# A change to a kernel

A Trainium2 kernel in Tile for eight cores. Each change is traced through the code before it is run; then its result is given, and at the end why.

## The inputs

From the reference program:

~~~python
kernel_name = 'mk_seq_preln_d2_jaxref_r8_a04901'
~~~

The reference program's inputs, by name, type and shape, before any split over the cores:

~~~text
L0_attn_x: bfloat16 [4, 512, 256]
L0_attn_W_q: bfloat16 [256, 256]
L0_attn_W_k: bfloat16 [256, 256]
L0_attn_W_v: bfloat16 [256, 256]
L0_attn_W_o: bfloat16 [256, 256]
L0_ffn_Wr: bfloat16 [256, 12]
L0_ffn_br: bfloat16 [12]
L0_ffn_w1: bfloat16 [12, 256, 640]
L0_ffn_b1: bfloat16 [12, 640]
L0_ffn_w2: bfloat16 [12, 640, 256]
L0_ffn_b2: bfloat16 [12, 256]
L0_ffn_Wp1: bfloat16 [256, 128]
L0_ffn_bp1: bfloat16 [128]
L0_ffn_Wp2: bfloat16 [128, 1]
L0_ffn_bp2: bfloat16 [1]
L1_attn_kv_k: bfloat16 [32, 128, 256]
L1_attn_kv_v: bfloat16 [32, 128, 256]
L1_attn_Wq: bfloat16 [256, 256]
L1_attn_Wo: bfloat16 [256, 256]
L1_ffn_gate_w: bfloat16 [8, 256]
L1_ffn_w_gate: bfloat16 [8, 256, 176]
L1_ffn_w_up: bfloat16 [8, 256, 176]
L1_ffn_w_down: bfloat16 [8, 176, 256]
L1_ffn_shgate_w: bfloat16 [256]
L1_ffn_shw_gate: bfloat16 [256, 352]
L1_ffn_shw_up: bfloat16 [256, 352]
L1_ffn_shw_down: bfloat16 [352, 256]
~~~

## The kernel

This version passes the check below. Parts that the changes do not touch are left out, as marked.

~~~python
import numpy as np
import concourse.bass as bass
import concourse.tile as tile
from concourse import mybir
from concourse.masks import make_identity
from contextlib import ExitStack
BF = mybir.dt.bfloat16
HF = mybir.dt.float16
F32 = mybir.dt.float32
I32 = mybir.dt.int32
ACT = mybir.ActivationFunctionType
OP = mybir.AluOpType
AX = mybir.AxisListType
GROUP = [list(range(8))]
NH = 1760
NT = 14
def input_shard_spec():
    return {"L0_attn_x": ("core_a", None, None)}
def kernel(tc, ins, outs):
    nc = tc.nc
    PE, V, A, G = nc.tensor, nc.vector, nc.scalar, nc.gpsimd
    ins = {k: v[tuple(slice(None) for _ in v.shape)] for k, v in ins.items()}
    x = ins["L0_attn_x"]
    out = outs[0][:, :, :]
    with ExitStack() as es:
        pf = es.enter_context(tc.psum_pool(name="pf", bufs=1))
        F = lambda s, d, n: pf.tile(s, d, name=n, tag="f", bufs=1)
# ... lines 28 to 32 left out
        sp = es2.enter_context(tc.sbuf_pool(name="a0", bufs=1))
# ... lines 34 to 36 left out
        xb = early.tile([128, 4, 2, 256], BF, name="xb")
# ... lines 38 to 41 left out
        def load(name, shape, src, eng=nc.sync, dtype=BF, pool=None):
            t = (pool or wp).tile(shape, dtype, name=name)
            eng.dma_start(out=t[:], in_=src)
            return t
# ... lines 46 to 50 left out
        kf = ins["L1_attn_kv_k"].rearrange("n b d -> (n b) d").rearrange("(p t) d -> p t d", t=32)
        vf = ins["L1_attn_kv_v"].rearrange("n b d -> (n b) d").rearrange("(p t) d -> p t d", t=32)
        kraw, vraw, w1, w2, bulk = [None] * 8, [None] * 8, [None] * 12, [None] * 12, []
        SYNC = mybir.DependencyInfo(mybir.DependencyClass.Sync, mybir.DependencyReason.DATA)
        def big(out_, in_):
            d = nc.sync.dma_start(out=out_, in_=in_)
            if len(bulk) >= 3:
                tc.add_manual_dep(d.ins, bulk[-3].ins.name, SYNC)
            if held:
                tc.add_manual_dep(d.ins, held.pop().ins.name, SYNC)
            bulk.append(d)
        held = []
        def hold(inst):
            held[:] = [inst]
        def load_kv(dst, src, c):
            t = kvp.tile([128, 4, 256], BF, name="kv", tag="kv", bufs=8)
            big(t[:], src[:, c * 4:(c + 1) * 4, :])
            dst[c] = t
        def load_w(e):
            w1[e] = wp.tile([128, 2, 640], BF, name=f"w1_{e}")
            big(w1[e][:], kt2(ins["L0_ffn_w1"][e]))
            w2[e] = wp.tile([128, 5, 256], BF, name=f"w2_{e}")
            big(w2[e][:], ins["L0_ffn_w2"][e].rearrange("(t p) h -> p t h", p=128))
        wr = load("wr", [128, 2, 12], kt2(ins["L0_ffn_Wr"]), nc.scalar)
        br = load("br", [1, 12], ins["L0_ffn_br"].rearrange("(o e) -> o e", o=1), nc.scalar)
        b1 = load("b1", [60, 128], ins["L0_ffn_b1"].rearrange("e (t p) -> (e t) p", p=128), nc.scalar)
        for c in range(4):
            load_kv(kraw, kf, c)
        for e in range(5):
            load_w(e)
        for c in range(4, 8):
            load_kv(kraw, kf, c)
        for e in range(5, 8):
            load_w(e)
        b2 = load("b2", [12, 256], ins["L0_ffn_b2"])
        wp1 = load("wp1", [128, 2, 128], kt2(ins["L0_ffn_Wp1"]))
        bp1 = load("bp1", [1, 128], ins["L0_ffn_bp1"].rearrange("(o p) -> o p", o=1))
        wp2 = load("wp2", [1, 128], ins["L0_ffn_Wp2"].rearrange("p o -> o p"))
        bp2 = load("bp2", [1, 1], ins["L0_ffn_bp2"].rearrange("(p o) -> p o", o=1))
        wq1 = load("wq1", [128, 2, 256], kt2(ins["L1_attn_Wq"]), pool=early)
        wo1 = load("wo1", [128, 2, 256], kt2(ins["L1_attn_Wo"]), pool=early)
        gw = load("gw", [8, 256], ins["L1_ffn_gate_w"], pool=early)
        shg = load("shg", [1, 256], ins["L1_ffn_shgate_w"].rearrange("(o d) -> o d", o=1), pool=early)
        idf = const.tile([128, 128], F32, name="idf")
        make_identity(nc, idf[:])
        idb = const.tile([128, 128], BF, name="idb")
        G.tensor_copy(idb[:], idf[:])
        idh = const.tile([128, 128], HF, name="idh")
        idi = G.tensor_copy(idh[:], idf[:])
        onesf = const.tile([128, 128], F32, name="onesf")
        V.memset(onesf[:], 1.0)
        epst = const.tile([128, 1], F32, name="epst")
        V.memset(epst[:], 1e-5)
        parm = const.tile([128, 2], F32, name="parm")
        V.reduce_sum(parm[:], idf[:].rearrange("p (a b d) -> p b a d", b=2, d=16), axis=AX.XY)
        sel9f = const.tile([9, NT * 128], BF, name="sel9f")
        vp = wp.tile([128, 32, 16, 32], BF, name="vp")
# ... lines 108 to 115 left out
        def rstd(var, n, pool, nm):
            ln = pool.tile([128, n, 1], F32, name=f"ln{nm}")
            A.activation(ln[:], var, ACT.Ln, bias=epst[:])
            rs = pool.tile([128, n, 1], F32, name=f"rs{nm}")
            ex = A.activation(rs[:], ln[:], ACT.Exp, scale=-0.5)
            return rs, ex
        def ln_stats(xs, pool, nm):
            n = len(xs)
            mv = pool.tile([128, n, 2], F32, name=f"mv{nm}")
            for i, xx in enumerate(xs):
                st = pool.tile([128, 6], F32, name=f"st{nm}{i}")
                V.bn_stats(st[:], xx)
                V.bn_aggr(mv[:, i, :], st[:])
            return mv
        def ln_apply(xs, outs_, mv, pool, nm, act_from=99):
            n = len(xs)
            rs, ex = rstd(mv[:, :, 1:2], n, pool, nm)
            if act_from < n:
                nb = pool.tile([128, n, 1], F32, name=f"nb{nm}")
                V.scalar_tensor_tensor(nb[:], mv[:, :, 0:1], -1.0, rs[:], OP.mult, OP.mult)
            for i, xx in enumerate(xs):
                if i < act_from:
                    V.tensor_scalar(outs_[i], xx, mv[:, i, 0:1], rs[:, i, :], OP.subtract, OP.mult)
                else:
                    A.activation(outs_[i], xx, ACT.Identity, bias=nb[:, i, :], scale=rs[:, i, :])
            return ex
        kT1 = act.tile([128, 2, 4096], BF, name="kT1")
        vbase = nc.vector.snap((nc.vector.partition_id() // 4) * 4)
        x1 = act.tile([128, 2, 256], F32, name="x1")
        x2 = act.tile([128, 2, 256], F32, name="x2")
        acc = act.tile([128, 2, 256], F32, name="acc")
        xTb = act.tile([128, 2, 2, 128], HF, name="xTb")
        mwf = act.tile([128, 2, 12], F32, name="mwf")
        mwT = act.tile([12, 2, 128], HF, name="mwT")
        qe = act.tile([128, 2, 2, 2, 128], HF, name="qe")
        b1T = act.tile([128, 60], F32, name="b1T")
        wqT = act.tile([128, 2, 256], BF, name="wqT")
        woT = act.tile([128, 2, 256], BF, name="woT")
        g9 = act.tile([128, 2, 9], F32, name="g9")
        wp1f = act.tile([128, 2, 128], F32, name="wp1f")
        on = act.tile([128, 2, 256], HF, name="on")
        def moe(g, ph, py, on_act):
            def relu(hr, t, src, e):
                bb = b1T[:, e * 5 + t:e * 5 + t + 1]
                if on_act and t < 4:
                    A.activation(hr[:, t, :], src, ACT.Relu, bias=bb)
                else:
                    V.tensor_scalar(hr[:, t, :], src, bb, 0.0, OP.add, OP.max)
            def up(dst, e, t):
                for k in range(2):
                    PE.matmul(dst, w1[e][:, k, t * 128:(t + 1) * 128], xTb[:, g, k, :], start=(k == 0), stop=(k == 1))
            def scale_add(src, e):
                if e == 0:
                    V.tensor_scalar(acc[:, g, :], src, mwf[:, g, e:e + 1], None, OP.mult)
                else:
                    V.scalar_tensor_tensor(acc[:, g, :], src, mwf[:, g, e:e + 1], acc[:, g, :], OP.mult, OP.add)
            prev = None
            for e in range(13):
                if e < 12:
                    hr = act.tile([128, 5, 128], HF, name="hr", tag="hr", bufs=12)
                    hp = ph([128, 4, 128], F32, "hp")
                    for t in range(4):
                        up(hp[:, t, :], e, t)
                    yield
                    for t in range(4):
                        relu(hr, t, hp[:, t, :], e)
                    yield
                yp = py([128, 512], F32, "yp")
                if e < 12:
                    up(yp[:, 256:384], e, 4)
                if prev is not None:
                    for t in range(5):
                        PE.matmul(yp[:, 0:256], prev[:, t, :], w2[e - 1][:, t, :], start=(t == 0), stop=(t == 4))
                if e == 12:
                    PE.matmul(yp[:, 256:512], mwT[:, g, :], b2[:], start=True, stop=True)
                yield
                if e < 12:
                    relu(hr, 4, yp[:, 256:384], e)
                if prev is not None:
                    scale_add(yp[:, 0:256], e - 1)
                if e == 12:
                    V.tensor_add(acc[:, g, :], yp[:, 256:512], acc[:, g, :])
                prev = hr
                yield
        gate_mm = []
        def gate_q(g, pt_, sp, idle):
            pT = pt_([128, 2], F32, "pT")
            for k in range(2):
                PE.matmul(pT[:, k:k + 1], acc[:, g, k * 128:(k + 1) * 128], onesf[:, 0:1], start=True, stop=True)
            yield
            pTs = sp.tile([128, 2], F32, name=f"pTs{g}")
            V.tensor_scalar(pTs[:], pT[:], 1.0 / 512.0, None, OP.mult)
            yield
            z1 = pt_([1, 128], F32, "z1")
            for k in range(2):
                PE.matmul(z1[:], pTs[:, k:k + 1], wp1f[:, k, :], start=(k == 0), stop=(k == 1))
            yield
            zm = sp.tile([1, 128], F32, name=f"zm{g}")
            V.scalar_tensor_tensor(zm[:], bp1[:], 0.25, z1[:], OP.mult, OP.add)
            yield
            zall = sp.tile([1, 8, 128], F32, name="zall", tag="zall", bufs=1)
            with tc.collective(replica_groups=GROUP, shared_outs=[zall[:]], sems=1) as cc:
                (recv,) = cc.sems
                cc.remote_dma_broadcast_einops(zall[:], zm[:], remote_sem=recv, repeat="R p f -> S p R f")
                cc.wait_inc(recv, 16, acquire=[zall[:]])
            xs = sp.tile([128, 256], F32, name=f"xs{g}")
            V.tensor_add(xs[:], acc[:, g, :], x1[:, g, :])
            thr = sp.tile([1, 1], F32, name=f"thr{g}")
            V.tensor_scalar(thr[:], bp2[:], -1.0, float(np.log(7.0 / 3.0)), OP.mult, OP.add)
            for _ in range(idle):
                yield
            zs = sp.tile([1, 128], F32, name=f"zs{g}")
            V.reduce_sum(zs[:], zall[:, bass.ds(vbase, 4), :].rearrange("p r f -> p f r"), axis=AX.X)
            z2 = sp.tile([1, 1], F32, name=f"z2{g}")
            V.scalar_tensor_tensor(zs[:], zs[:], 0.0, wp2[:], OP.max, OP.mult, accum_out=z2[:])
            V.tensor_scalar(z2[:], z2[:], thr[:], -0.8, OP.is_gt, OP.mult)
            yield
            gp = pt_([128, 1], F32, "gp")
            gate_mm.append(PE.matmul(gp[:], onesf[0:1, :], z2[:], start=True, stop=True))
            yield
            V.scalar_tensor_tensor(x2[:, g, :], acc[:, g, :], gp[:], xs[:], OP.mult, OP.add)
            mv = ln_stats([x2[:, g, :]], sp, f"c{g}")
            yield
            yield
            xn2 = sp.tile([128, 256], HF, name=f"xn2{g}")
            ln_apply([x2[:, g, :]], [xn2[:]], mv, sp, f"c{g}")
            yield
            tp = pt_([128, 2, 128], HF, "tpx")
            for k in range(2):
                PE.transpose(tp[:, k, :], xn2[:, k * 128:(k + 1) * 128], idh[:])
            yield
            xT2 = sp.tile([128, 2, 128], HF, name=f"xT2{g}")
            V.tensor_copy(xT2[:], tp[:])
            yield
            qp = pt_([128, 2, 128], F32, "qp")
            for hf in range(2):
                for k in range(2):
                    PE.matmul(qp[:, hf, :], wqT[:, k, hf * 128:(hf + 1) * 128], xT2[:, k, :], start=(k == 0), stop=(k == 1))
            yield
            V.tensor_scalar(qe[:, g, :, 0, :], qp[:], parm[:, 0:1], None, OP.mult)
            if g == 0:
                A.activation(qe[:, g, :, 1, :], qp[:], ACT.Copy, scale=parm[:, 1:2])
            else:
                V.tensor_scalar(qe[:, g, :, 1, :], qp[:], parm[:, 1:2], None, OP.mult)
            yield
        def ffn(g, ph, sp, tail):
            tp = ph([128, 2, 128], HF, "tpo")
            for k in range(2):
                PE.transpose(tp[:, k, :], on[:, g, k * 128:(k + 1) * 128], idh[:])
            yield
            onT = sp.tile([128, 2, 128], HF, name="onT")
            V.tensor_copy(onT[:], tp[:])
            yield
            xp = ph([128, 256], F32, "xp")
            for k in range(2):
                PE.matmul(xp[:], onT[:, k, :], woT[:, k, :], start=(k == 0), stop=(k == 1))
            yield
            x3 = sp.tile([128, 256], F32, name="x3")
# ... lines 274 to 276 left out
            yield
            xn3 = sp.tile([128, 256], F32, name="xn3")
            ex = ln_apply([x3[:]], [xn3[:]], mv, sp, "d")
            if tail:
                with tc.issue_after(ex.ins):
                    A.preload_act_table_set("exp_and_others")
            yield
            tp = ph([128, 2, 128], F32, "tpf")
            for k in range(2):
                PE.transpose(tp[:, k, :], xn3[:, k * 128:(k + 1) * 128], idf[:])
            yield
            xTb3 = sp.tile([128, 2, 128], HF, name="xTb3")
            xTf = sp.tile([128, 2, 128], F32, name="xTf")
            V.tensor_copy(xTf[:], tp[:])
            V.tensor_copy(xTb3[:], tp[:])
            yield
            lp = ph([128, 9], F32, "lp")
            for k in range(2):
                PE.matmul(lp[:], xTf[:, k, :], g9[:, k, :], start=(k == 0), stop=(k == 1))
            yield
            lg = sp.tile([128, 9], F32, name="lg")
            V.tensor_copy(lg[:], lp[:])
            m8 = sp.tile([128, 8], F32, name="m8")
            V.max(m8[:], lg[:, 0:8])
            nm = sp.tile([128, 1], F32, name="nm")
            V.tensor_scalar(nm[:], m8[:, 0:1], -1.0, None, OP.mult)
            cf = sp.tile([128, 8], F32, name="cf")
            V.tensor_scalar(cf[:], lg[:, 0:8], m8[:, 1:2], None, OP.is_ge)
            yield
            yield
            ex = sp.tile([128, 8], F32, name="ex")
            A.activation(ex[:], lg[:, 0:8], ACT.Exp, bias=nm[:])
            sg = sp.tile([128, 1], F32, name="sg")
            A.activation(sg[:], lg[:, 8:9], ACT.Tanh, scale=0.5)
            s2 = sp.tile([128, 1], F32, name="s2")
            V.scalar_tensor_tensor(cf[:], ex[:], 1.0, cf[:], OP.mult, OP.mult, accum_out=s2[:])
            V.reciprocal(s2[:], s2[:])
            cmb = sp.tile([128, 9], HF, name="cmb")
            V.tensor_scalar(cmb[:, 0:8], cf[:], s2[:], 0.5, OP.mult, OP.mult)
            V.tensor_scalar(cmb[:, 8:9], sg[:], 0.25, 0.25, OP.mult, OP.add)
            yield
            ctp = ph([9, 128], HF, "ctp")
            PE.transpose(ctp[:], cmb[:], idh[:])
            yield
            cT = sp.tile([9, 128], HF, name="cT")
            V.tensor_copy(cT[:], ctp[:])
            yield
            cbs = sp.tile([128, NT, 128], HF, name="cbs")
            for c in range(4):
                n = min(4, NT - c * 4)
                cb = ph([128, n, 128], F32, "cb")
                for i in range(n):
                    PE.matmul(cb[:, i, :], sel9f[:, (c * 4 + i) * 128:(c * 4 + i + 1) * 128], cT[:], start=True, stop=True)
                yield
                if tail:
                    A.copy(cbs[:, c * 4:c * 4 + n, :], cb[:])
                else:
                    V.tensor_copy(cbs[:, c * 4:c * 4 + n, :], cb[:])
                yield
            h3 = sp.tile([128, NT, 128], HF, name="h3")
            for tt in range(7):
                gu = ph([128, 2, 2, 128], F32, "gu")
                rs = [128 if 2 * tt + i < 13 else 96 for i in range(2)]
                for i in range(2):
                    t = 2 * tt + i
                    cs = slice(t * 128, t * 128 + rs[i])
                    for k in range(2):
                        PE.matmul(gu[0:rs[i], 0, i, :], wg[:, k, cs], xTb3[:, k, :], start=(k == 0), stop=(k == 1))
                    for k in range(2):
                        PE.matmul(gu[0:rs[i], 1, i, :], wu[:, k, cs], xTb3[:, k, :], start=(k == 0), stop=(k == 1))
                yield
                parts = [(0, 2, 128)] if rs[1] == 128 else [(0, 1, 128), (1, 2, 96)]
                for a, b, r in parts:
                    sl = slice(2 * tt + a, 2 * tt + b)
                    th_ = sp.tile([128, 2, 128], HF, name="th", tag="th", bufs=3)
                    A.activation(th_[0:r, a:b, :], gu[0:r, 0, a:b, :], ACT.Tanh, scale=0.5)
                    h1 = sp.tile([128, 2, 128], HF, name="h1", tag="h1", bufs=3)
                    V.scalar_tensor_tensor(h1[0:r, a:b, :], th_[0:r, a:b, :], 1.0, gu[0:r, 0, a:b, :], OP.add, OP.mult)
                    V.tensor_mul(h3[0:r, sl, :], h1[0:r, a:b, :], gu[0:r, 1, a:b, :])
                    V.tensor_mul(h3[0:r, sl, :], h3[0:r, sl, :], cbs[0:r, sl, :])
                yield
            yo = ph([128, 256], F32, "yo")
            for t in range(NT):
                r = 128 if t < 13 else 96
                PE.matmul(yo[:], h3[0:r, t, :], wd[0:r, t, :], start=(t == 0), stop=(t == NT - 1))
                if t in (4, 9):
                    yield
                    yield
            yield
            x4 = sp.tile([128, 256], BF, name="x4")
            V.tensor_add(x4[:], yo[:], x3[:])
            ev = sp.tile([128, 8, 256], BF, name="ev")
            with tc.collective(replica_groups=GROUP, shared_outs=[ev[:]], sems=1) as cc:
                (recv,) = cc.sems
                cc.remote_dma_broadcast_einops(ev[:], x4[:], remote_sem=recv, repeat="R p f -> S p R f")
                cc.wait_inc(recv, 16, acquire=[ev[:]])
            ov = out.rearrange("(a b) (c p) d -> b p a c d", b=2, p=128)
            for a in range(2):
                nc.sync.dma_start(out=ov[g, :, a], in_=ev[:, a * 4:(a + 1) * 4, :])
            yield
        with tc.psum_pool(name="pre", bufs=1) as ps:
            T = lambda shape, dt, name: ps.tile(shape, dt, name=name, tag="t", bufs=2)
            M = lambda shape, dt, name: ps.tile(shape, dt, name=name, tag="m", bufs=3)
            K = lambda shape, dt, name: ps.tile(shape, dt, name=name, tag="k", bufs=2)
            xn = sp.tile([128, 2, 4, 256], HF, name="xn")
# ... lines 382 to 386 left out
            for nm, w in (("q", wq), ("k", wk), ("v", wv)):
# ... lines 388 to 391 left out
                wT[nm] = sp.tile([128, 2, 256], BF, name=f"w{nm}T")
                A.copy(wT[nm][:], tp[:])
            wa = sp.tile([128, 2, 256], HF, name="wa")
            wvo = sp.tile([128, 2, 256], HF, name="wvo")
# ... lines 396 to 401 left out
            wrf = sp.tile([128, 2, 12], F32, name="wrf")
            brf = sp.tile([1, 12], F32, name="brf")
            brb = sp.tile([128, 12], F32, name="brb")
            st = sp.tile([128, 2, 24], F32, name="stt")
            def ktrans(c):
                for k in range(2):
                    ktp = K([128, 512], BF, "ktp")
                    for j in range(4):
                        PE.transpose(ktp[:, j * 128:(j + 1) * 128], kraw[c][:, j, k * 128:(k + 1) * 128], idb[:])
                    if k == 0 or c < 4:
                        A.copy(kT1[:, k, c * 512:(c + 1) * 512], ktp[:])
                    else:
                        V.tensor_copy(kT1[:, k, c * 512:(c + 1) * 512], ktp[:])
            def l0(g):
                xnT = sp.tile([128, 2, 512], HF, name=f"xnT{g}")
# ... lines 417 to 427 left out
                q2 = sp.tile([128, 2, 128], HF, name=f"q2{g}")
# ... lines 429 to 433 left out
                nmx = sp.tile([128, 1], F32, name=f"nmx{g}")
                V.reduce_max(nmx[:], s[:], axis=AX.X)
                V.tensor_scalar(nmx[:], nmx[:], -1.0 / 16.0, None, OP.mult)
                p0 = sp.tile([128, 4, 128], HF, name=f"p0{g}")
                zz = sp.tile([128, 1], F32, name=f"zz{g}")
                A.activation(p0[:].rearrange("p j t -> p (j t)"), s[:], ACT.Exp, bias=nmx[:], scale=1.0 / 16.0, accum_out=zz[:])
                rz = sp.tile([128, 1], F32, name=f"rz{g}")
# ... lines 441 to 445 left out
                pT0 = sp.tile([128, 4, 128], HF, name=f"pT0{g}")
# ... lines 447 to 452 left out
                oxs = sp.tile([128, 2, 128], HF, name=f"oxs{g}")
# ... lines 454 to 460 left out
                xn1 = sp.tile([128, 256], F32, name=f"xn1{g}")
# ... lines 462 to 466 left out
                xTf = sp.tile([128, 2, 128], F32, name=f"xTf0{g}")
# ... lines 468 to 473 left out
                lg = sp.tile([128, 12], F32, name=f"lg0{g}")
                V.tensor_add(lg[:], lp[:], brb[:])
                m8 = sp.tile([128, 8], F32, name=f"m80{g}")
                V.max(m8[:], lg[:])
                nm = sp.tile([128, 1], F32, name=f"nm0{g}")
                V.tensor_scalar(nm[:], m8[:, 0:1], -1.0, None, OP.mult)
                ex = sp.tile([128, 12], F32, name=f"ex0{g}")
                z = sp.tile([128, 1], F32, name=f"z0{g}")
                A.activation(ex[:], lg[:], ACT.Exp, bias=nm[:], accum_out=z[:])
                V.tensor_scalar(st[:, g, 12:24], lg[:], m8[:, 2:3], None, OP.is_ge)
                rz2 = sp.tile([128, 1], F32, name=f"rz2{g}")
                V.reciprocal(rz2[:], z[:])
                V.tensor_scalar(ex[:], ex[:], -1.0, None, OP.add)
                sl = sp.tile([128, 12], F32, name=f"sl0{g}")
                A.activation(sl[:], ex[:], ACT.Exp, scale=rz2[:])
                s3 = sp.tile([128, 1], F32, name=f"s3{g}")
# ... lines 490 to 497 left out
            while live:
                for g in list(live):
                    if g == 1 and step < 1:
                        continue
                    try:
                        next(gens[g])
                    except StopIteration:
                        live.remove(g)
                if step == 0:
                    V.tensor_copy(wrf[:], wr[:])
                    V.tensor_copy(brf[:], br[:])
                    bp_ = T([128, 12], F32, "brp")
                    PE.matmul(bp_[:], onesf[0:1, :], brf[:], start=True, stop=True)
                    V.tensor_copy(brb[:], bp_[:])
                if step == 2:
                    btp = T([128, 60], BF, "btp")
                    PE.transpose(btp[:], b1[:], idb[0:60, 0:60])
                    V.tensor_copy(b1T[:], btp[:])
                if step in (2, 4, 6, 7):
                    ktrans((2, 4, 6, 7).index(step))
                step += 1
            V.tensor_copy(wp1f[:], wp1[:])
            sps = T([1, 24], F32, "sps")
            for g in range(2):
                PE.matmul(sps[:], onesf[:, 0:1], st[:, g, :], start=(g == 0), stop=(g == 1))
            mine = sp.tile([1, 24], F32, name="mine")
            every = sp.tile([1, 8, 24], F32, name="every")
            V.tensor_copy(mine[:], sps[:])
            with tc.collective(replica_groups=GROUP, shared_outs=[every[:]], sems=1) as cc:
                (recv,) = cc.sems
                cc.remote_dma_broadcast_einops(every[:], mine[:], remote_sem=recv, repeat="R p f -> S p R f")
                cc.wait_inc(recv, 16, acquire=[every[:]])
            wps = T([128, 24], F32, "wps")
            for r in range(8):
                got = PE.matmul(wps[:], onesf[0:1, :], every[:, r, :], start=(r == 0), stop=(r == 7))
            hold(got)
            for e in range(8, 12):
                load_w(e)
            for c in range(4):
                load_kv(vraw, vf, c)
            web = sp.tile([128, 12], F32, name="web")
            V.tensor_scalar(web[:], wps[:, 12:24], 1.0, None, OP.max)
            V.reciprocal(web[:], web[:])
            V.tensor_mul(web[:], web[:], wps[:, 0:12])
            for g in range(2):
                V.tensor_mul(mwf[:, g, :], st[:, g, 12:24], web[:])
            def vcopy(c):
                G.tensor_copy(vp[:, c * 4:(c + 1) * 4, :, 0:16], vraw[c][:].rearrange("p t (h d) -> p t h d", d=16))
            def prep():
                mtp = T([12, 2, 128], F32, "mtp")
                for g in range(2):
                    PE.transpose(mtp[:, g, :], mwf[:, g, :], idf[:])
                V.tensor_copy(mwT[:], mtp[:])
                yield
                for c in range(4):
                    vcopy(c)
                for dst, w in ((wqT, wq1), (woT, wo1)):
                    tp = T([128, 2, 256], BF, "tpw1")
                    for jt in range(2):
                        for it in range(2):
                            PE.transpose(tp[:, it, jt * 128:(jt + 1) * 128], w[:, jt, it * 128:(it + 1) * 128], idb[:])
                    V.tensor_copy(dst[:], tp[:])
                    yield
                tp = T([128, 2, 10], BF, "tp9")
                for k in range(2):
                    PE.transpose(tp[:, k, 0:8], gw[:, k * 128:(k + 1) * 128], idb[0:8, 0:8])
                    PE.transpose(tp[:, k, 8:9], shg[:, k * 128:(k + 1) * 128], idb[0:1, 0:1])
                V.tensor_copy(g9[:], tp[:, :, 0:9])
                yield
            extra = prep()
            moe_a = moe(0, M, K, True)
            moe_b = moe(1, F, F, False)
            done = object()
            for n, _ in enumerate(moe_a):
                if n % 4 == 3:
                    next(extra, done)
            for _ in extra:
                pass
            for n, _ in enumerate(gate_q(0, T, act, 1)):
                if n == 3:
                    for c in range(4, 8):
                        ktrans(c)
                    for _ in range(6):
                        next(moe_b)
                if n == 6:
                    hold(gate_mm[0])
                    for c in range(4, 8):
                        load_kv(vraw, vf, c)
                        vcopy(c)
        es2.close()
        sp = es.enter_context(tc.sbuf_pool(name="a3", bufs=1, reuse_waits="tile"))
        fw = es.enter_context(tc.sbuf_pool(name="fw", bufs=1, reuse_waits="tile"))
        wg = fw.tile([128, 2, NH], BF, name="wg")
        wu = fw.tile([128, 2, NH], BF, name="wu")
# ... lines 592 to 596 left out
        wd = fw.tile([128, NT, 256], BF, name="wd")
# ... lines 598 to 600 left out
        with tc.psum_pool(name="pS", bufs=1, reuse_waits="tile") as ps, \
                tc.manual_schedule(engines={mybir.EngineType.PE, mybir.EngineType.Activation, mybir.EngineType.DVE}):
            og = {}
            def scores(g, hg, kq):
                hf, par = hg // 2, hg % 2
                s = [ps.tile([128, 2, 512], F32, name="s", tag="s", bufs=3) for _ in range(2)]
                for kk in range(4):
                    kt = kq * 4 + kk
                    for j in range(4):
                        PE.matmul(s[j // 2][:, j % 2, kk * 128:(kk + 1) * 128], kT1[j * 32:(j + 1) * 32, hf, kt * 128:(kt + 1) * 128],
                                  qe[j * 32:(j + 1) * 32, g, hf, par, :], start=True, stop=True, tile_position=(j * 32, 0))
                return s
            def expo(s):
                p = sp.tile([128, 2, 512], BF, name="p", tag="p", bufs=6)
                A.activation(p[:], s[:], ACT.Exp, scale=0.25)
                return p
            def pv(g, hg, kq, p):
                hf, par = hg // 2, hg % 2
                if kq == 0:
                    og[g, hg] = ps.tile([128, 128], F32, name="og", tag="og", bufs=1)
                o = og[g, hg]
                for kk in range(4):
                    kt = kq * 4 + kk
                    for j in range(4):
                        PE.matmul(o[j * 32:(j + 1) * 32, :], vp[:, kt, hf * 8 + 2 * j + par, :], p[j // 2][:, j % 2, kk * 128:(kk + 1) * 128],
                                  start=(kt == 0), stop=(kt == 31), tile_position=(0, j * 32))
            def norm(g, hg, kq):
                hf, par = hg // 2, hg % 2
                o = og[g, hg]
                if kq == 7:
                    osb = sp.tile([128, 128], F32, name="osb", tag="osb", bufs=2)
                    V.tensor_copy(osb[:], o[:])
                    ot = pf.tile([128, 4, 32], F32, name="ot", tag="f")
                    PE.transpose(ot[:].rearrange("p h d -> p (h d)"), osb[:], idf[:])
                    zr = sp.tile([128, 4, 1], F32, name="zr", tag="zr", bufs=2)
                    V.reciprocal(zr[:], ot[:, :, 16:17])
                    V.tensor_mul(on[:, g, :].rearrange("p (f j b d) -> p f b j d", f=2, j=4, b=2)[:, hf, par], ot[:, :, 0:16], zr[:].to_broadcast([128, 4, 16]))
            def filler():
                yield from moe_b
                yield from gate_q(1, F, act, 7)
            units = [(g, hg, kq) for g in range(2) for hg in range(4) for kq in range(8)]
            fill = filler()
            s = scores(*units[0])
            p = [expo(s[0]), expo(s[1])]
            for u, unit in enumerate(units):
                if u == 31:
                    for _ in fill:
                        pass
                if u == 33:
                    fill = ffn(0, F, sp, False)
                if u + 1 < len(units):
                    s = scores(*units[u + 1])
                next(fill, done)
                pv(*unit, p)
                if u + 1 < len(units):
                    p = [expo(s[0])]
                    next(fill, done)
                    norm(*unit)
                    p.append(expo(s[1]))
                else:
                    for _ in fill:
                        pass
                    norm(*unit)
        with tc.psum_pool(name="pt4", bufs=6, reuse_waits="tile") as ps:
            for _ in ffn(1, lambda s, d, n: ps.tile(s, d, name=n, tag="f4", bufs=6), sp, True):
                pass
~~~

## The check

Each version is built for the chip and then run in the instruction-level simulator with its race detector on. The run must end, and the outputs must be finite and agree with the reference within bounds. A version can fail by a data race, a semaphore race, a deadlock, NaN or inf, wrong values, a read of memory that it has not written, or a refusal by the build. The simulator fills memory that was never written with NaN and refuses most reads of bytes that still belong to an earlier tile. Tile gives a tile its slot at its first write; tiles of one tag take their slots in the order in which the code first writes them, while other ready work may be reordered; a deadlock over slots is found when the kernel is built.

## Change 1, to the kernel above

~~~diff
--- before.py
+++ after.py
@@ -78,9 +78,7 @@
             load_kv(kraw, kf, c)
         for e in range(5):
             load_w(e)
-        for c in range(4, 8):
-            load_kv(kraw, kf, c)
-        for e in range(5, 8):
+        for e in range(5, 10):
             load_w(e)
         b2 = load("b2", [12, 256], ins["L0_ffn_b2"])
         wp1 = load("wp1", [128, 2, 128], kt2(ins["L0_ffn_Wp1"]))
@@ -140,6 +138,9 @@
                     A.activation(outs_[i], xx, ACT.Identity, bias=nb[:, i, :], scale=rs[:, i, :])
             return ex
         kT1 = act.tile([128, 2, 4096], BF, name="kT1")
+        mine8 = act.tile([8, 128], F32, name="mine8")
+        wp2b = act.tile([128, 128], F32, name="wp2b")
+        thr = act.tile([128, 1], F32, name="thr")
         vbase = nc.vector.snap((nc.vector.partition_id() // 4) * 4)
         x1 = act.tile([128, 2, 256], F32, name="x1")
         x2 = act.tile([128, 2, 256], F32, name="x2")
@@ -154,13 +155,40 @@
         g9 = act.tile([128, 2, 9], F32, name="g9")
         wp1f = act.tile([128, 2, 128], F32, name="wp1f")
         on = act.tile([128, 2, 256], HF, name="on")
-        def moe(g, ph, py, on_act):
+        def moe_up(g, ph):
+            hrs = [act.tile([128, 5, 128], HF, name="hr", tag="hr", bufs=12) for _ in range(12)]
+            jobs = []
+            for q in range(3):
+                jobs += [[(e, t) for t in range(4)] for e in range(4 * q, 4 * q + 4)] + [[(e, 4) for e in range(4 * q, 4 * q + 4)]]
+            for job in jobs:
+                hp = ph([128, 4, 128], F32, "hp")
+                for i, (e, t) in enumerate(job):
+                    for k in range(2):
+                        PE.matmul(hp[:, i, :], w1[e][:, k, t * 128:(t + 1) * 128], xTb[:, g, k, :], start=(k == 0), stop=(k == 1))
+                for i, (e, t) in enumerate(job):
+                    bb = b1T[:, e * 5 + t:e * 5 + t + 1]
+                    if i % 2 == 0:
+                        A.activation(hrs[e][:, t, :], hp[:, i, :], ACT.Relu, bias=bb)
+                    else:
+                        V.tensor_scalar(hrs[e][:, t, :], hp[:, i, :], bb, 0.0, OP.add, OP.max)
+            return hrs
+        def moe_down(g, hrs, py):
+            for e in range(12):
+                yp = py([128, 256], F32, "yp")
+                for t in range(5):
+                    PE.matmul(yp[:], hrs[e][:, t, :], w2[e][:, t, :], start=(t == 0), stop=(t == 4))
+                if e == 0:
+                    V.tensor_scalar(acc[:, g, :], yp[:], mwf[:, g, e:e + 1], None, OP.mult)
+                else:
+                    V.scalar_tensor_tensor(acc[:, g, :], yp[:], mwf[:, g, e:e + 1], acc[:, g, :], OP.mult, OP.add)
+                if e == 6:
+                    bp = py([128, 256], F32, "bp")
+                    PE.matmul(bp[:], mwT[:, g, :], b2[:], start=True, stop=True)
+                    V.tensor_add(acc[:, g, :], bp[:], acc[:, g, :])
+        def moe(g, ph, py):
             def relu(hr, t, src, e):
                 bb = b1T[:, e * 5 + t:e * 5 + t + 1]
-                if on_act and t < 4:
-                    A.activation(hr[:, t, :], src, ACT.Relu, bias=bb)
-                else:
-                    V.tensor_scalar(hr[:, t, :], src, bb, 0.0, OP.add, OP.max)
+                V.tensor_scalar(hr[:, t, :], src, bb, 0.0, OP.add, OP.max)
             def up(dst, e, t):
                 for k in range(2):
                     PE.matmul(dst, w1[e][:, k, t * 128:(t + 1) * 128], xTb[:, g, k, :], start=(k == 0), stop=(k == 1))
@@ -213,26 +241,22 @@
             zm = sp.tile([1, 128], F32, name=f"zm{g}")
             V.scalar_tensor_tensor(zm[:], bp1[:], 0.25, z1[:], OP.mult, OP.add)
             yield
-            zall = sp.tile([1, 8, 128], F32, name="zall", tag="zall", bufs=1)
+            zall = sp.tile([8, 128], F32, name=f"zall{g}")
             with tc.collective(replica_groups=GROUP, shared_outs=[zall[:]], sems=1) as cc:
                 (recv,) = cc.sems
-                cc.remote_dma_broadcast_einops(zall[:], zm[:], remote_sem=recv, repeat="R p f -> S p R f")
+                cc.remote_dma_broadcast_einops(zall[:], zm[:], remote_sem=recv, repeat="R p f -> S (R p) f")
                 cc.wait_inc(recv, 16, acquire=[zall[:]])
             xs = sp.tile([128, 256], F32, name=f"xs{g}")
             V.tensor_add(xs[:], acc[:, g, :], x1[:, g, :])
-            thr = sp.tile([1, 1], F32, name=f"thr{g}")
-            V.tensor_scalar(thr[:], bp2[:], -1.0, float(np.log(7.0 / 3.0)), OP.mult, OP.add)
             for _ in range(idle):
                 yield
-            zs = sp.tile([1, 128], F32, name=f"zs{g}")
-            V.reduce_sum(zs[:], zall[:, bass.ds(vbase, 4), :].rearrange("p r f -> p f r"), axis=AX.X)
-            z2 = sp.tile([1, 1], F32, name=f"z2{g}")
-            V.scalar_tensor_tensor(zs[:], zs[:], 0.0, wp2[:], OP.max, OP.mult, accum_out=z2[:])
-            V.tensor_scalar(z2[:], z2[:], thr[:], -0.8, OP.is_gt, OP.mult)
-            yield
-            gp = pt_([128, 1], F32, "gp")
-            gate_mm.append(PE.matmul(gp[:], onesf[0:1, :], z2[:], start=True, stop=True))
-            yield
+            zb = pt_([128, 128], F32, "zb")
+            gate_mm.append(PE.matmul(zb[:], mine8[:], zall[:], start=True, stop=True))
+            yield
+            zs = sp.tile([128, 128], F32, name=f"zs{g}")
+            gp = sp.tile([128, 1], F32, name=f"gp{g}")
+            V.scalar_tensor_tensor(zs[:], zb[:], 0.0, wp2b[:], OP.max, OP.mult, accum_out=gp[:])
+            V.tensor_scalar(gp[:], gp[:], thr[:], -0.8, OP.is_gt, OP.mult)
             V.scalar_tensor_tensor(x2[:, g, :], acc[:, g, :], gp[:], xs[:], OP.mult, OP.add)
             mv = ln_stats([x2[:, g, :]], sp, f"c{g}")
             yield
@@ -277,9 +301,6 @@
             yield
             xn3 = sp.tile([128, 256], F32, name="xn3")
             ex = ln_apply([x3[:]], [xn3[:]], mv, sp, "d")
-            if tail:
-                with tc.issue_after(ex.ins):
-                    A.preload_act_table_set("exp_and_others")
             yield
             tp = ph([128, 2, 128], F32, "tpf")
             for k in range(2):
@@ -305,15 +326,19 @@
             yield
             yield
             ex = sp.tile([128, 8], F32, name="ex")
-            A.activation(ex[:], lg[:, 0:8], ACT.Exp, bias=nm[:])
+            exi = A.activation(ex[:], lg[:, 0:8], ACT.Exp, bias=nm[:])
+            if tail:
+                with tc.issue_after(exi.ins):
+                    A.preload_act_table_set("silu_and_others")
             sg = sp.tile([128, 1], F32, name="sg")
             A.activation(sg[:], lg[:, 8:9], ACT.Tanh, scale=0.5)
             s2 = sp.tile([128, 1], F32, name="s2")
             V.scalar_tensor_tensor(cf[:], ex[:], 1.0, cf[:], OP.mult, OP.mult, accum_out=s2[:])
             V.reciprocal(s2[:], s2[:])
             cmb = sp.tile([128, 9], HF, name="cmb")
-            V.tensor_scalar(cmb[:, 0:8], cf[:], s2[:], 0.5, OP.mult, OP.mult)
-            V.tensor_scalar(cmb[:, 8:9], sg[:], 0.25, 0.25, OP.mult, OP.add)
+            w = 1.0 if tail else 0.5
+            V.tensor_scalar(cmb[:, 0:8], cf[:], s2[:], w, OP.mult, OP.mult)
+            V.tensor_scalar(cmb[:, 8:9], sg[:], 0.5 * w, 0.5 * w, OP.mult, OP.add)
             yield
             ctp = ph([9, 128], HF, "ctp")
             PE.transpose(ctp[:], cmb[:], idh[:])
@@ -328,31 +353,33 @@
                 for i in range(n):
                     PE.matmul(cb[:, i, :], sel9f[:, (c * 4 + i) * 128:(c * 4 + i + 1) * 128], cT[:], start=True, stop=True)
                 yield
-                if tail:
-                    A.copy(cbs[:, c * 4:c * 4 + n, :], cb[:])
-                else:
-                    V.tensor_copy(cbs[:, c * 4:c * 4 + n, :], cb[:])
+                V.tensor_copy(cbs[:, c * 4:c * 4 + n, :], cb[:])
                 yield
             h3 = sp.tile([128, NT, 128], HF, name="h3")
-            for tt in range(7):
-                gu = ph([128, 2, 2, 128], F32, "gu")
-                rs = [128 if 2 * tt + i < 13 else 96 for i in range(2)]
-                for i in range(2):
-                    t = 2 * tt + i
+            step = 2 if tail else 1
+            for t0 in range(0, NT, step):
+                gu = ph([128, 2, step, 128], F32, "gu")
+                rs = [128 if t0 + i < 13 else 96 for i in range(step)]
+                for i in range(step):
+                    t = t0 + i
                     cs = slice(t * 128, t * 128 + rs[i])
                     for k in range(2):
                         PE.matmul(gu[0:rs[i], 0, i, :], wg[:, k, cs], xTb3[:, k, :], start=(k == 0), stop=(k == 1))
                     for k in range(2):
                         PE.matmul(gu[0:rs[i], 1, i, :], wu[:, k, cs], xTb3[:, k, :], start=(k == 0), stop=(k == 1))
                 yield
-                parts = [(0, 2, 128)] if rs[1] == 128 else [(0, 1, 128), (1, 2, 96)]
+                parts = [(0, step, rs[0])] if len(set(rs)) == 1 else [(0, 1, 128), (1, 2, 96)]
                 for a, b, r in parts:
-                    sl = slice(2 * tt + a, 2 * tt + b)
-                    th_ = sp.tile([128, 2, 128], HF, name="th", tag="th", bufs=3)
-                    A.activation(th_[0:r, a:b, :], gu[0:r, 0, a:b, :], ACT.Tanh, scale=0.5)
-                    h1 = sp.tile([128, 2, 128], HF, name="h1", tag="h1", bufs=3)
-                    V.scalar_tensor_tensor(h1[0:r, a:b, :], th_[0:r, a:b, :], 1.0, gu[0:r, 0, a:b, :], OP.add, OP.mult)
-                    V.tensor_mul(h3[0:r, sl, :], h1[0:r, a:b, :], gu[0:r, 1, a:b, :])
+                    sl = slice(t0 + a, t0 + b)
+                    th_ = sp.tile([128, 2, 128], HF, name="th", tag="th", bufs=7)
+                    if tail:
+                        A.activation(th_[0:r, a:b, :], gu[0:r, 0, a:b, :], ACT.Silu)
+                        V.tensor_mul(h3[0:r, sl, :], th_[0:r, a:b, :], gu[0:r, 1, a:b, :])
+                    else:
+                        A.activation(th_[0:r, a:b, :], gu[0:r, 0, a:b, :], ACT.Tanh, scale=0.5)
+                        h1 = sp.tile([128, 2, 128], HF, name="h1", tag="h1", bufs=2)
+                        V.scalar_tensor_tensor(h1[0:r, a:b, :], th_[0:r, a:b, :], 1.0, gu[0:r, 0, a:b, :], OP.add, OP.mult)
+                        V.tensor_mul(h3[0:r, sl, :], h1[0:r, a:b, :], gu[0:r, 1, a:b, :])
                     V.tensor_mul(h3[0:r, sl, :], h3[0:r, sl, :], cbs[0:r, sl, :])
                 yield
             yo = ph([128, 256], F32, "yo")
@@ -516,25 +543,26 @@
                 if step in (2, 4, 6, 7):
                     ktrans((2, 4, 6, 7).index(step))
                 step += 1
-            V.tensor_copy(wp1f[:], wp1[:])
             sps = T([1, 24], F32, "sps")
             for g in range(2):
                 PE.matmul(sps[:], onesf[:, 0:1], st[:, g, :], start=(g == 0), stop=(g == 1))
             mine = sp.tile([1, 24], F32, name="mine")
-            every = sp.tile([1, 8, 24], F32, name="every")
+            every = sp.tile([8, 24], F32, name="every")
             V.tensor_copy(mine[:], sps[:])
             with tc.collective(replica_groups=GROUP, shared_outs=[every[:]], sems=1) as cc:
                 (recv,) = cc.sems
-                cc.remote_dma_broadcast_einops(every[:], mine[:], remote_sem=recv, repeat="R p f -> S p R f")
+                cc.remote_dma_broadcast_einops(every[:], mine[:], remote_sem=recv, repeat="R p f -> S (R p) f")
                 cc.wait_inc(recv, 16, acquire=[every[:]])
             wps = T([128, 24], F32, "wps")
-            for r in range(8):
-                got = PE.matmul(wps[:], onesf[0:1, :], every[:, r, :], start=(r == 0), stop=(r == 7))
+            got = PE.matmul(wps[:], onesf[0:8, :], every[:], start=True, stop=True)
             hold(got)
-            for e in range(8, 12):
+            for e in range(10, 12):
                 load_w(e)
+            for c in range(4, 8):
+                load_kv(kraw, kf, c)
             for c in range(4):
                 load_kv(vraw, vf, c)
+            hrs = moe_up(0, M)
             web = sp.tile([128, 12], F32, name="web")
             V.tensor_scalar(web[:], wps[:, 12:24], 1.0, None, OP.max)
             V.reciprocal(web[:], web[:])
@@ -544,10 +572,19 @@
             def vcopy(c):
                 G.tensor_copy(vp[:, c * 4:(c + 1) * 4, :, 0:16], vraw[c][:].rearrange("p t (h d) -> p t h d", d=16))
             def prep():
-                mtp = T([12, 2, 128], F32, "mtp")
-                for g in range(2):
-                    PE.transpose(mtp[:, g, :], mwf[:, g, :], idf[:])
-                V.tensor_copy(mwT[:], mtp[:])
+                V.tensor_copy(wp1f[:], wp1[:])
+                row = sp.tile([1, 264], F32, name="row")
+                V.memset(row[:, 0:8], 0.0)
+                V.memset(row[:, bass.ds(vbase, 4)], 1.0)
+                V.tensor_copy(row[:, 8:136], wp2[:])
+                V.tensor_scalar(row[:, 136:137], bp2[:], -1.0, float(np.log(7.0 / 3.0)), OP.mult, OP.add)
+                tp = T([128, 129], F32, "tpg")
+                PE.matmul(tp[:], onesf[0:1, :], row[:, 8:137], start=True, stop=True)
+                V.tensor_copy(wp2b[:], tp[:, 0:128])
+                V.tensor_copy(thr[:], tp[:, 128:129])
+                tp = T([8, 128], F32, "tpm")
+                PE.matmul(tp[:], row[:, 0:8], onesf[0:1, :], start=True, stop=True)
+                V.tensor_copy(mine8[:], tp[:])
                 yield
                 for c in range(4):
                     vcopy(c)
@@ -564,22 +601,22 @@
                     PE.transpose(tp[:, k, 8:9], shg[:, k * 128:(k + 1) * 128], idb[0:1, 0:1])
                 V.tensor_copy(g9[:], tp[:, :, 0:9])
                 yield
-            extra = prep()
-            moe_a = moe(0, M, K, True)
-            moe_b = moe(1, F, F, False)
+            mtp = T([12, 2, 128], F32, "mtp")
+            for g in range(2):
+                PE.transpose(mtp[:, g, :], mwf[:, g, :], idf[:])
+            V.tensor_copy(mwT[:], mtp[:])
+            moe_down(0, hrs, K)
+            for _ in prep():
+                pass
+            moe_b = moe(1, F, F)
             done = object()
-            for n, _ in enumerate(moe_a):
-                if n % 4 == 3:
-                    next(extra, done)
-            for _ in extra:
-                pass
-            for n, _ in enumerate(gate_q(0, T, act, 1)):
+            for n, _ in enumerate(gate_q(0, T, act, 0)):
                 if n == 3:
                     for c in range(4, 8):
                         ktrans(c)
-                    for _ in range(6):
+                    for _ in range(12):
                         next(moe_b)
-                if n == 6:
+                if n == 4:
                     hold(gate_mm[0])
                     for c in range(4, 8):
                         load_kv(vraw, vf, c)
@@ -624,20 +661,30 @@
                     for j in range(4):
                         PE.matmul(o[j * 32:(j + 1) * 32, :], vp[:, kt, hf * 8 + 2 * j + par, :], p[j // 2][:, j % 2, kk * 128:(kk + 1) * 128],
                                   start=(kt == 0), stop=(kt == 31), tile_position=(0, j * 32))
-            def norm(g, hg, kq):
-                hf, par = hg // 2, hg % 2
-                o = og[g, hg]
+            osbs = {}
+            def take(g, hg, kq):
                 if kq == 7:
-                    osb = sp.tile([128, 128], F32, name="osb", tag="osb", bufs=2)
-                    V.tensor_copy(osb[:], o[:])
-                    ot = pf.tile([128, 4, 32], F32, name="ot", tag="f")
-                    PE.transpose(ot[:].rearrange("p h d -> p (h d)"), osb[:], idf[:])
-                    zr = sp.tile([128, 4, 1], F32, name="zr", tag="zr", bufs=2)
-                    V.reciprocal(zr[:], ot[:, :, 16:17])
-                    V.tensor_mul(on[:, g, :].rearrange("p (f j b d) -> p f b j d", f=2, j=4, b=2)[:, hf, par], ot[:, :, 0:16], zr[:].to_broadcast([128, 4, 16]))
+                    osbs[hg] = sp.tile([128, 128], F32, name="osb", tag="osb", bufs=4)
+                    V.tensor_copy(osbs[hg][:], og[g, hg][:])
+            def norm(g, ph, hgs):
+                n = len(hgs)
+                ot = ph([128, n, 4, 32], F32, "ot")
+                for i, hg in enumerate(hgs):
+                    PE.transpose(ot[:, i, :, :].rearrange("p h d -> p (h d)"), osbs[hg][:], idf[:])
+                yield
+                zr = sp.tile([128, 4, 4, 1], F32, name="zr", tag="zr", bufs=2)
+                V.reciprocal(zr[:, 0:n], ot[:, :, :, 16:17])
+                for i, hg in enumerate(hgs):
+                    V.tensor_mul(on[:, g, :].rearrange("p (f j b d) -> p f b j d", f=2, j=4, b=2)[:, hg // 2, hg % 2], ot[:, i, :, 0:16],
+                                 zr[:, i].to_broadcast([128, 4, 16]))
+                yield
             def filler():
                 yield from moe_b
-                yield from gate_q(1, F, act, 7)
+                yield from gate_q(1, F, act, 5)
+            def later():
+                yield from norm(0, F, (0, 1, 2, 3))
+                yield from ffn(0, F, sp, False)
+                yield from norm(1, F, (0, 1, 2))
             units = [(g, hg, kq) for g in range(2) for hg in range(4) for kq in range(8)]
             fill = filler()
             s = scores(*units[0])
@@ -646,21 +693,23 @@
                 if u == 31:
                     for _ in fill:
                         pass
-                if u == 33:
-                    fill = ffn(0, F, sp, False)
+                if u == 32:
+                    fill = later()
                 if u + 1 < len(units):
                     s = scores(*units[u + 1])
                 next(fill, done)
                 pv(*unit, p)
+                take(*unit)
                 if u + 1 < len(units):
                     p = [expo(s[0])]
                     next(fill, done)
-                    norm(*unit)
                     p.append(expo(s[1]))
                 else:
                     for _ in fill:
                         pass
-                    norm(*unit)
         with tc.psum_pool(name="pt4", bufs=6, reuse_waits="tile") as ps:
-            for _ in ffn(1, lambda s, d, n: ps.tile(s, d, name=n, tag="f4", bufs=6), sp, True):
+            W = lambda s, d, n: ps.tile(s, d, name=n, tag="f4", bufs=6)
+            for _ in norm(1, W, (3,)):
                 pass
+            for _ in ffn(1, W, sp, True):
+                pass
~~~

### Trace

**Step 1. Inventory, in diff order.**
- Loads: experts 5..9 come early; kraw 4..7 move later (tag `kv`, 8 slots).
- New act tiles `mine8` [8,128], `wp2b` [128,128], `thr` [128,1].
- `moe_up`/`moe_down` replace the generator for g=0 (tag `hr` 12 slots, PSUM tags `m`, `k`); `moe` loses `on_act`.
- `gate_q`: `zall{g}` [8,128], new repeat string, PE selection into `zb`, SBUF `gp`.
- `ffn`: Silu table preload and Silu in the tail, weight `w`, gate-up `step`, `th` 7 slots, `h1` 2.
- Statistics: `every` [8,24], one matmul.
- `prep`: `row`, `tpg`, `tpm`; `wp1f` moves there. `mtp` precedes `moe_down`.
- Driver: idle 0, 12 advances of `moe_b`, hold at n==4.
- Attention: `take`, generator `norm`, `later`, `osb` 4 slots, `zr` [128,4,4,1].

**Step 2. kv slots.** First writes run kraw0..3, kraw4..7, vraw0..3, vraw4..7. The first eight fill the tag. vraw0 reuses kraw0's slot, whose reader is `ktrans(0)` at step 2; `ktrans(0..3)` at steps 2, 4, 6, 7 are already traced. vraw4..7 can reuse kraw4..7, read by `ktrans(c)` at n==3, before the loads at n==4. `hold(got)` now falls on w1[10], and nothing feeding `got` reads a later load. No cycle.

**Step 3. `moe_up`.** Jobs are 3 × (4+1) = 15. Job 0 is (0,0..3), job 4 is (0..3,4), job 14 is (8..11,4). Every (e,t) pair of 60 occurs once. `hp` is 4×128×4 = 2048 bytes, one bank. Could one `start` damage a neighbour group? The clear touches bits only, per the Trainium skill's PSUM page, and each k-pair finishes before the next starts, so completed columns keep their data. ScalarE and VectorE both read this bank; the accesses are tracked by Tile, which serializes two engines on one bank. Twelve `hr` tiles fit twelve slots, first written in order e=0..11.

**Step 4. `moe_down`.** e=0 writes `acc` with a plain multiply; e=6 accumulates its expert and then adds `bp`; e=11 ends. `mwT` is written from `mtp` immediately before the call. `moe_b` then reuses `hr` slots, each freed by the five matmuls of its expert. All of those are traced before the first `next(moe_b)`.

**Step 5. Gate selection.** `row[:,0:8]` is zeroed, then four ones are placed at vbase, which is 0 or 4. The rank-1 matmul gives mine8[p,m] = row[p]. `mine8.T @ zall` therefore puts the sum of the four ranks' rows on all 128 partitions. The tensor memset and both copies into `row` cover 0:137, exactly what the matmuls read. `tpg` is 129 fp32 columns, 516 bytes. `thr` equals ln(7/3)−bp2 on each partition, and `gp` becomes −0.8 or 0 as before. `zb` is the only PSUM tensor input of its VectorE instruction. `wp1f`, `wp2b`, `thr`, `mine8` all come from `prep`, drained before `gate_q(0)`.

**Step 6. Yields in `gate_q(0)`.** n=0 `pT`, 1 `pTs`, 2 `z1`, 3 `zm`, then the collective and `zb` with idle 0, n=4. `gate_mm[0]` exists at n==4. The Pool-side `vcopy(4)` depends through vraw4 on this matmul, whose collective is traced earlier. The scheduler sees that dependency, so the trigger cannot be put behind it.

**Step 7. Broadcast shape.** Is `"R p f -> S (R p) f"` consistent with [8,128] and [8,24]? R=8, p=1 gives 8 partitions, one row per sender, replacing eight segments of one partition. The destination rows are disjoint and `wait_inc(recv,16, acquire=...)` stays. For statistics, `onesf[0:8,:]` sums all eight rows, equal to the old eight-matmul chain. The helper's treatment of a rank-dependent partition is not stated by the Trainium skill; a residual risk.

**Step 8. `osb` and `later`.** Takes occur at u=7,15,23,31 and 39,47,55,63. `norm(0)` starts with the first `next` of u=32 and transposes all four, freeing slots before u=39. Could `norm(1,(0,1,2))` start before the take at u=55? By that take, 47 advances have been made. The printed yields of non-tail `ffn` are: 3 to `xp`, one after the omitted lines, then `xn3`, `tpf`, `xTb3`, `lp` (8), two after `cf` (10), `cmb`, `ctp`, `cT` (13), 8 for `cbs` (21), 28 for gate-up (49), 5 around `yo` (54), last 55. Three lines there are left out and can only add a yield. With two for `norm(0)`, the transposes of `norm(1)` are advance 58 or later, at u=60 or later. All three tiles are the g=1 ones. `norm(1,W,(3,))` follows the take at u=63.

**Step 9. Manual order.** `og` has one slot; pv at u=8 waits for the copy in `take` at u=7, which waits only for earlier pv. `F` has one bank: each writer's readers are emitted in the next slice, before the next writer. `moe_b` has 50 yields; 12 advances finish e=2, with 38 left before the drain at u==31, so qe for g=1 is written before `scores` of unit 32. PE waiting for `zall1` depends on `zm`, earlier on VectorE, and on peers with the same order.

**Step 10. `ffn` shapes and values.** With step 1, t0=13 gives rs=[96], parts (0,1,96). In the tail, t0=12 gives (0,1,128),(1,2,96). The old pair was 2·silu times half weights; the tail is silu times w=1, with 0.5·tanh+0.5 for the shared gate. Both agree. The ScalarE page lists `Silu`; the set name `silu_and_others` is not stated by the Trainium skill. Exp is issued before the preload, and only Tanh and Silu follow.

**Step 11. SBUF bytes, 32-byte padding.** Net change: act −3072 (`zall`) −32 (`thr`) +1024 = −2080; a3 +2048 (`th`) −512 (`h1`) +1024 (`osb`) +64 (`zr`) = +2624; total +544. Visible totals in the attention phase, with persistent wp: wp 96128, const 5184, act 54624, a3 35620, fw 21248, sum 212804. The SBUF page's usable 208 KiB is about 212992, leaving 188. Pool lifetimes are partly left out, so this is tight yet under the limit.

**Step 12. Forecast.** No race, stale tile or value change emerges. The riskiest new access is `norm(1, F, (0, 1, 2))` reading `osbs`, closed by `yield from ffn(0, F, sp, False)` ahead of it, which delays it to u=60 or later. Remaining doubts are the space margin, the partition-wise broadcast and the Silu set, all build-side. A pass is forecast.

Verdict before the run: it passes the check (chance of passing: 75 in 100).

### Result

The version passed the check.

## Why change 1 passed

A near version read memory that it had not written, or went out of bounds:

~~~text
concourse.bass_interp.WorkerFailure: Worker process crashed during simulation: 1 (exit code 1), 2 (exit code 1), 3 (exit code 1), 4 (exit code 1), 5 (exit code 1), 6 (exit code 1), 7 (exit code 1), 8 (exit code 1)
Worker 1 raised RuntimeError: Attempt to read data for sbuf tensor mwT_238 (id: 64) accessed memory that's uninitialized
(The other workers' errors are in this exception's `raised`, and on stderr.)
~~~

From that version to this one:

~~~diff
--- before.py
+++ after.py
@@ -587,9 +587,4 @@
                 V.tensor_copy(mine8[:], tp[:])
                 yield
-                mtp = T([12, 2, 128], F32, "mtp")
-                for g in range(2):
-                    PE.transpose(mtp[:, g, :], mwf[:, g, :], idf[:])
-                V.tensor_copy(mwT[:], mtp[:])
-                yield
                 for c in range(4):
                     vcopy(c)
@@ -607,4 +602,8 @@
                 V.tensor_copy(g9[:], tp[:, :, 0:9])
                 yield
+            mtp = T([12, 2, 128], F32, "mtp")
+            for g in range(2):
+                PE.transpose(mtp[:, g, :], mwf[:, g, :], idf[:])
+            V.tensor_copy(mwT[:], mtp[:])
             moe_down(0, hrs, K)
             for _ in prep():
~~~

The easiest place to break is `moe_down`. At `e == 6` it runs `PE.matmul(bp[:], mwT[:, g, :], b2[:], start=True, stop=True)`, and it is a plain function, so every read is traced at the call. Before change 1, `moe` was a generator and `next(extra, done)` at `n % 4 == 3` wrote `mwT` long before the `e == 12` read.

This version keeps the order explicit: the two transposes into `mtp` and `V.tensor_copy(mwT[:], mtp[:])` stand directly above `moe_down(0, hrs, K)`. Tile therefore orders the matmul after the copy.

In the near version those lines sat inside `prep()`, which is first advanced by `for _ in prep():` after `moe_down`. No earlier write of `mwT` existed, so no dependency could protect the read. The message names `mwT_238` as uninitialized; the reading instruction is not named, but the `e == 6` matmul is the only reader traced before the write.

The rule comes from the message and the code: a read of never-written SBUF by such a matmul is refused, and Tile orders a read only after writes traced before it.

Both `every` and `zall` stay protected because their reads wait for the count declared in `wait_inc` through `acquire=`.

The trace in hindsight. Step 4 decided it: `mwT` is written from `mtp` immediately before the call.

Step 11 is false in "a3 35620", "sum 212804" and "leaving 188": the printed tiles give 35616 and 212800 bytes, and the page's 208 KiB is approximate, so no exact margin follows. It also rested on partly left-out pool lifetimes; the build's success settles that the kernel fits.

Step 5 is false in "both copies into `row`": there is one `tensor_copy` and one `tensor_scalar`, besides two memsets. The coverage 0:137 stands.

Step 8 used left-out lines, which can only delay `norm(1)`. Its 47 recounts correctly, and so do 58 and u=60 as the earliest.

The pass settles the doubts of steps 7 and 10 for build and simulator: the `(R p)` broadcast and `silu_and_others`. A chip run is not run.

To carry over. When a generator that was interleaved with setup work becomes a plain function called before that setup is drained, list each tile the function reads and find its write above the call.
